# A change to a kernel

A Trainium2 kernel in Tile. Each change is traced through the code before it is run; then its result is given, and at the end why.

## The inputs

The reference program's inputs, by name, type and shape:

~~~text
L0_attn_x: float32 [16, 512, 128]
L0_attn_qkv_w: float32 [384, 128]
L0_attn_qkv_b: float32 [384]
L0_attn_proj_w: float32 [128, 128]
L0_attn_proj_b: float32 [128]
L0_ffn_router_w: float32 [160, 128]
L0_ffn_expert_bias: float32 [160]
L0_ffn_w_gate: float32 [160, 64, 128]
L0_ffn_w_down: float32 [160, 128, 64]
L0_ffn_w_gate_shared: float32 [64, 128]
L0_ffn_w_down_shared: float32 [128, 64]
L0_c: float32 [16, 128]
L0_wmod: float32 [128, 768]
~~~

## The kernel

This version passes the check below.

~~~python
from contextlib import ExitStack
from collections import deque
from types import SimpleNamespace
import concourse.bass as bass
import concourse.tile as tile
from concourse import mybir
from concourse._compat import with_exitstack
FP = mybir.dt.float32
BF = mybir.dt.bfloat16
I32 = mybir.dt.int32
AF = mybir.ActivationFunctionType
ALU = mybir.AluOpType
AX = mybir.AxisListType
PSUM = bass.MemoryType.PSUM
SA, CA, GA, SB, CB, GB = range(6)
NB = 16
S = 512
D = 128
P = 128
NBLK = S // P
H = 16
HD = 8
HP = 32
GH = P // HP
NG = H // GH
NREP = 4
MROW = 96
VW = 168
E = 160
I = 64
NC = E * I // P
GROUPS = (2, 3, 3, 2, 2, 2, 1, 1)
TOPK = 8
FAR = 1e30
LAG = 3
PACE, RATE = 1.3, 2.3
AFTER, LATER, AHEAD, SLACK = 0.8, 3.0, 3.0, 3.0
URGENT = 3
EPS = 1e-5
TOPK_EPS = 1e-9
ROUTED = 2.5
SCALE = HD ** -0.5
def slot_blocks(batches):
    return TOPK * NBLK * batches + NC
NKM = slot_blocks(max(GROUPS))
def spare(batches):
    return 8 if batches > 1 else 6
def heads_of(v):
    return v[:, :, 0 : H * (HD + 1)].rearrange("p n (h e) -> p n h e", e=HD + 1)
@with_exitstack
def block_kernel(ctx: ExitStack, tc: tile.TileContext, t: dict, out: bass.AP):
    nc = tc.nc
    PE, SP = mybir.EngineType.PE, mybir.EngineType.SP
    ctx.enter_context(
        tc.manual_schedule(engines={PE, SP, mybir.EngineType.Activation, mybir.EngineType.DVE})
    )
    const = ctx.enter_context(tc.tile_pool(name="const", bufs=1))
    sb = ctx.enter_context(tc.tile_pool(name="sb", bufs=1))
    now = SimpleNamespace(ps=None, pairs=3)
    steps = Steps()
    vec, act = Counted(nc.vector, steps, "vec"), Counted(nc.scalar, steps, "act")
    def load(name, shape, dt=FP, rows=False, pool=const):
        dst = pool.tile(shape, dt, tag=name, name=name)
        nc.sync.dma_start(out=dst, in_=t[name].partition_broadcast(P) if rows else t[name])
        return dst
    def mm(out_, lhsT, rhs, start=True, stop=True, share=1):
        steps.last = nc.tensor.matmul(out_, lhsT=lhsT, rhs=rhs, start=start, stop=stop).ins
        n = 1
        for d in rhs.shape[1:]:
            n *= d
        steps.work(max(n, 64) * (4 if rhs.dtype == FP else 1) / share / 2400)
    def turned(out_, in_, ident):
        steps.last = nc.tensor.transpose(out_, in_, ident).ins
        steps.work(0.11 if in_.dtype == FP else 0.06)
    xs = {}
    def fetch_x(b):
        xs[b] = sb.tile([P, NBLK, D], FP, tag="x", name="x", bufs=5)
        nc.sync.dma_start(out=xs[b], in_=t["x"][b].rearrange("(n p) d -> p n d", p=P))
    fetch_x(0)
    with tc.tile_pool(name="pmod", bufs=1, space=PSUM) as pp, tc.tile_pool(
        name="smod", bufs=1
    ) as sp:
        mod = modulation(nc, t, const, pp, sp)
        wproj = load("wprojT", [D, D])
        bv, bproj = load("bv", [D, 1], pool=sp), load("bproj", [D, 1], pool=sp)
        bias_e = load("bias_e", [1, E], pool=sp)
        gated = const.tile([D, NB], FP, tag="gated", name="gated")
        pb_ = pp.tile([D, 1], FP)
        mm(pb_, wproj, bv)
        nc.vector.tensor_tensor(bproj, pb_, bproj, ALU.add)
        nc.vector.tensor_scalar(gated, mod[:, GA, :], bproj, None, ALU.mult)
        bias3 = const.tile([3, E], BF, tag="bias3", name="bias3")
        three_ = sp.tile([1, 3, E], BF)
        nc.vector.tensor_copy(three_[:, 0, :], bias_e)
        nc.vector.tensor_tensor(bias_e, bias_e, three_[:, 0, :], ALU.subtract)
        nc.vector.tensor_copy(three_[:, 1, :], bias_e)
        nc.vector.tensor_tensor(three_[:, 2, :], bias_e, three_[:, 1, :], ALU.subtract)
        for i in range(3):
            nc.sync.dma_start(out=bias3[i : i + 1, :], in_=three_[:, i, :])
    attn = ExitStack()
    sa = attn.enter_context(tc.tile_pool(name="attn", bufs=1))
    now.ps = attn.enter_context(tc.tile_pool(name="attn_ps", bufs=1, space=PSUM))
    c = SimpleNamespace(
        ident=load("ident", [P, P]),
        wqk=load("wqk", [D, 2, 2, D], pool=sa),
        bqk=load("bqk", [D, 2, 2], pool=sa),
        turn=load("turn", [D, 2, S], pool=sa),
        wv=load("wvT", [D, D], pool=sa),
        identb=load("identb", [P, P], BF),
        mask_q=load("mask_q", [P, 2, P], BF, pool=sa),
        mask_k=load("mask_k", [P, 2, P], BF, pool=sa),
        wproj=wproj,
        onesb=load("onesb", [P, P], BF),
    )
    def load_rest():
        c.wrout = load("wroutT", [D, E])
        c.wgs = load("wgsT", [D, I])
        c.wds = load("wdsT", [I, D])
        c.ones = load("ones", [P, 1])
        c.earlier = load("earlier", [P, P], BF)
        c.high = load("high", [P, E])
        c.half = load("half", [2, P], BF)
        c.many = load("many", [1, P], BF)
        c.pairs = load("pairs", [NC, 2, NC])
        c.spread = load("spread", [NC, 2, E])
        c.table = load("table", [P, 2, NKM])
    eps = const.tile([P, 1], FP, tag="eps", name="eps")
    nc.vector.memset(eps, EPS)
    minus = const.tile([P, 1], FP, tag="minus", name="minus")
    nc.vector.memset(minus, -1.0)
    zeros = const.tile([P, 2, D], FP, tag="zeros", name="zeros")
    nc.vector.memset(zeros, 0.0)
    def bank2():
        return now.ps.tile([P, 2, S], FP, tag="s", name="s", bufs=now.pairs)
    def bank(shape=None, dt=FP):
        return now.ps.tile(shape or [P, S], dt, tag="o", name="o", bufs=1)
    stat = const.tile([P, 2, NB * NBLK, 2], FP, tag="stat", name="stat")
    def moments(kind, b, blocks):
        for j in blocks:
            six = sb.tile([P, 6], FP, tag="six", name="six", bufs=2)
            vec.bn_stats(six, xs[b][:, j, :])
            vec.bn_aggr(stat[:, kind, b * NBLK + j, :], six)
    def invert(kind, b):
        s = stat[:, kind, b * NBLK : (b + 1) * NBLK, 1]
        act.activation(s, s, AF.Ln, bias=eps)
        act.activation(s, s, AF.Exp, scale=-0.5)
    def offsets(kind, b):
        m = stat[:, kind, b * NBLK : (b + 1) * NBLK, 0]
        s = stat[:, kind, b * NBLK : (b + 1) * NBLK, 1]
        vec.scalar_tensor_tensor(m, m, -1.0, s, ALU.mult, ALU.mult)
    def normalize(y, kind, b):
        for j in range(NBLK):
            n = b * NBLK + j
            act.activation(
                y[:, j, :],
                xs[b][:, j, :],
                AF.Identity,
                bias=stat[:, kind, n, 0:1],
                scale=stat[:, kind, n, 1:2],
            )
    NO_SYNC = mybir.DependencyInfo(mybir.DependencyClass.NoSync, mybir.DependencyReason.DATA)
    SYNC = mybir.DependencyInfo(mybir.DependencyClass.Sync, mybir.DependencyReason.DATA)
    behind = []
    def in_order(ins):
        if behind:
            tc.add_manual_dep(ins, behind[-1].name, NO_SYNC, reason="order of issue")
        behind.append(ins)
    def paced(ins):
        if steps.last is not None:
            tc.add_manual_dep(ins, steps.last.name, SYNC, reason="pace")
        in_order(ins)
    def side(op, *args):
        in_order(getattr(nc.gpsimd, op)(*args).ins)
        return LATER
    reps = []
    for i in range(NREP):
        pair = [
            sa.tile([P, GH, S], BF, tag=f"{side_}rep{i}", name=f"{side_}rep{i}") for side_ in "qk"
        ]
        for rep in pair:
            (in_order(nc.gpsimd.memset(rep, 0.0).ins) if i else nc.vector.memset(rep, 0.0))
        ones_ = pair[1][MROW : MROW + 3]
        (in_order(nc.gpsimd.memset(ones_, 1.0).ins) if i else nc.vector.memset(ones_, 1.0))
        reps.append(pair)
    vs = [sa.tile([P, NBLK, VW], FP, tag=f"v{i}", name=f"v{i}") for i in range(3)]
    for v in vs:
        in_order(nc.gpsimd.memset(v, 0.0).ins)
        in_order(nc.gpsimd.memset(heads_of(v)[:, :, :, HD : HD + 1], 1.0).ins)
    parts = [tc.dram_tile([2, NG, 3 * HD, GH * S], BF, name=f"parts{i}") for i in range(3)]
    done = {}
    def prepare(b):
        for j in range(0, NBLK, 2):
            moments(0, b, (j, j + 1))
            yield
        invert(0, b)
        yield
        offsets(0, b)
        yield
        xn = sa.tile([P, NBLK, D], FP, tag="xn", name="xn")
        normalize(xn, 0, b)
        yield
        pt = bank2()[:, 0, :]
        for j in range(NBLK):
            turned(pt[:, j * P : (j + 1) * P], xn[:, j, :], c.ident)
        hT = sa.tile([D, S], FP, tag="hT", name="hT")
        act.activation(
            hT, pt, AF.Identity, bias=mod[:, SA, b : b + 1], scale=mod[:, CA, b : b + 1]
        )
        for work in (rotate(b, 0, hT), rotate(b, 1, hT), values(b, hT)):
            steps.add(3, work, AFTER)
        yield
    def rotate(b, side_, hT):
        pq = bank2()
        rot = sa.tile([P, 2, S], FP, tag="rot", name="rot", bufs=2)
        for n in range(2):
            mm(pq[:, n, :], c.wqk[:, n, side_, :], hT)
        for n in range(2):
            vec.scalar_tensor_tensor(
                rot[:, n, :],
                pq[:, n, :],
                c.bqk[:, n, side_ : side_ + 1],
                c.turn[:, n, :],
                ALU.add,
                ALU.mult,
            )
        yield
        r = rot[:, 0, :]
        vec.tensor_tensor(r, r, rot[:, 1, :], ALU.add)
        three = sa.tile([P, 3, S], BF, tag="three", name="three", bufs=2)
        act.copy(three[:, 0, :], r)
        yield
        yield side("tensor_tensor", r, r, three[:, 0, :], ALU.subtract)
        act.copy(three[:, 1, :], r)
        yield
        yield side("tensor_tensor", three[:, 2, :], r, three[:, 1, :], ALU.subtract)
        to = parts[b % 3]
        for i in range(3):
            if side_ == 0:
                out_ = to[0].rearrange("g (d i) t -> (g d) i t", i=3)[:, i, :]
            else:
                out_ = to[1][:, HD * i : HD * (i + 1), :]
            nc.sync.dma_start(out=out_, in_=three[:, i, :])
        done[b] = done.get(b, 0) + 1
    def values(b, hT):
        pv = bank2()[:, 0, :].rearrange("p (j d) -> p j d", d=D)
        for j in range(NBLK):
            mm(pv[:, j, :], hT[:, j * P : (j + 1) * P], c.wv)
        act.copy(
            heads_of(vs[b % 3])[:, :, :, 0:HD], pv.rearrange("p j (h d) -> p j h d", d=HD)
        )
        done[b] = done.get(b, 0) + 1
        yield
    def fetch(gg):
        b, g = divmod(gg, NG)
        q, k = (rep[0 : 9 * HD].rearrange("r h t -> r (h t)") for rep in reps[gg % NREP])
        of = parts[b % 3]
        nc.sync.dma_start(out=k, in_=of[1, g].unsqueeze(1).broadcast_to([3 * HD, 3, GH * S]))
        for j in range(3):
            nc.sync.dma_start(out=q[3 * HD * j : 3 * HD * (j + 1)], in_=of[0, g])
    def scores(gg, heads, spans, keys):
        q, k = reps[gg % NREP]
        s = bank2().rearrange("p a t -> p (a t)").rearrange("p (h t) -> p h t", h=len(heads))
        n_bank = len(heads) // 2
        for a, h in enumerate(heads):
            for m, (i, c0) in enumerate(spans):
                first = m == 0 and a % n_bank == 0
                blk = slice(i * P, (i + 1) * P)
                if keys:
                    mm(s[:, a, c0 : c0 + S - P * i], k[:, h, blk], q[:, h, i * P : S], first, False)
                else:
                    n = P * (i + 1)
                    mm(
                        s[:, a, c0 : c0 + n], q[0:MROW, h, blk], k[0:MROW, h, 0:n], first, False
                    )
        mask = c.mask_k if keys else c.mask_q
        for a in range(2):
            if len(heads) == 4:
                c0 = 0 if keys else P
                mm(s[:, 2 * a : 2 * a + 2, c0 : c0 + P], c.identb, mask, False, True)
            elif len(spans) == 2:
                c0 = 0 if keys else 2 * P
                to = s[:, a, c0 : c0 + 2 * P].rearrange("p (n t) -> p n t", n=2)
                mm(to, c.identb, mask, False, True)
            else:
                c0 = 0 if keys else S - P
                mm(s[:, a, c0 : c0 + P], c.identb, mask[:, 0, :], False, True)
        return s
    mins = {}
    def maxima(gg, heads, spans):
        if gg not in mins:
            mins[gg] = sa.tile([P, NBLK, GH], FP, tag="mins", name="mins", bufs=3)
        s = scores(gg, heads, spans, False)
        for i, c0 in spans:
            vec.tensor_reduce(
                mins[gg][:, i, heads.start : heads.stop],
                s[:, :, c0 : c0 + P * (i + 1)],
                AX.X,
                ALU.max,
                negate=True,
            )
    MAXIMA = (
        (range(0, 2), ((3, 0),)),
        (range(2, 4), ((3, 0),)),
        (range(0, 2), ((2, 0), (0, 3 * P))),
        (range(2, 4), ((2, 0), (0, 3 * P))),
        (range(0, 4), ((1, 0),)),
    )
    def shift(gg):
        m = mins.pop(gg)
        ms = sa.tile([P, NBLK, 3, GH], BF, tag="ms", name="ms", bufs=2)
        vec.tensor_copy(ms[:, :, 0, :], m)
        vec.tensor_tensor(m, m, ms[:, :, 0, :], ALU.subtract)
        vec.tensor_copy(ms[:, :, 1, :], m)
        vec.tensor_tensor(ms[:, :, 2, :], m, ms[:, :, 1, :], ALU.subtract)
        yield "o"
        pm = bank([3 * GH, S], BF)
        for j in range(NBLK):
            turned(pm[:, j * P : (j + 1) * P], ms[:, j].rearrange("p i h -> p (i h)"), c.identb)
        mT = sa.tile([3 * GH, S], BF, tag="mT", name="mT", bufs=2)
        act.copy(mT, pm)
        nc.sync.dma_start(out=reps[gg % NREP][0][MROW : MROW + 3], in_=mT)
        shifted.add(gg)
    shifted = set()
    WEIGHTS = {0: (0, 0), 3: (1, 0), 1: (1, P), 2: (2, 0)}
    EXPS = (
        (range(0, 2), ((0, 0),)),
        (range(2, 4), ((0, 0),)),
        (range(0, 2), ((3, 0), (1, P))),
        (range(2, 4), ((3, 0), (1, P))),
        (range(0, 4), ((2, 0),)),
    )
    pts = [
        sa.tile([P, GH, n], FP, tag=f"pT{i}", name=f"pT{i}") for i, n in enumerate((S, S, 2 * P))
    ]
    def exponentials(gg, heads, spans):
        s = scores(gg, heads, spans, True)
        pT = pts[WEIGHTS[spans[0][0]][0]]
        act.activation(pT[:, heads.start : heads.stop, :], s, AF.Exp, scale=SCALE)
    def weighted(gg, i, av):
        b, g = divmod(gg, NG)
        which, c0 = WEIGHTS[i]
        for r in range(GH):
            at = (GH * g + r) * (HD + 1)
            mm(
                av[HP * r : HP * (r + 1), i * P : S],
                vs[b % 3][:, i, at : at + HP],
                pts[which][:, r, c0 : c0 + S - P * i],
                i == 0,
                i == 2,
                share=GH,
            )
    def collect(g, avs, att):
        pt = bank()
        for j in range(NBLK):
            turned(pt[:, j * P : (j + 1) * P], avs[:, j * P : (j + 1) * P], c.ident)
        wide_ = pt.rearrange("p (j h d) -> p j h d", j=NBLK, d=HP)
        rs = sb.tile([P, NBLK, GH], FP, tag="rs", name="rs")
        vec.reciprocal(rs, wide_[:, :, :, HD])
        n = HD * GH
        vec.tensor_tensor(
            att[:, :, g * n : (g + 1) * n].rearrange("p j (h d) -> p j h d", d=HD),
            wide_[:, :, :, 0:HD],
            rs.unsqueeze(3).broadcast_to([P, NBLK, GH, HD]),
            ALU.mult,
        )
    def project(b, att):
        pt = bank2()[:, 0, :]
        for j in range(NBLK):
            turned(pt[:, j * P : (j + 1) * P], att[:, j, :], c.ident)
        aT = sb.tile([D, S], FP, tag="gT", name="aT")
        act.copy(aT, pt)
        yield
        py = bank2()[:, 0, :]
        mm(py, c.wproj, aT)
        yT = sb.tile([D, S], FP, tag="gT", name="yT")
        act.activation(
            yT, py, AF.Identity, bias=gated[:, b : b + 1], scale=mod[:, GA, b : b + 1]
        )
        yield
        pt = bank2()[:, 0, :]
        for j in range(NBLK):
            turned(pt[:, j * P : (j + 1) * P], yT[:, j * P : (j + 1) * P], c.ident)
        vec.tensor_tensor(xs[b], xs[b], pt.rearrange("p (j d) -> p j d", d=D), ALU.add)
        nc.sync.dma_start(out=rest[b], in_=xs[b])
    rest = [tc.dram_tile([P, NBLK, D], FP, name=f"rest{b}") for b in range(NB)]
    rows = [tc.dram_tile([P, NBLK, D], FP, name=f"rows{b}") for b in range(NB)]
    keys = [tc.dram_tile([P, NBLK, E], FP, name=f"keys{b}") for b in range(NB)]
    chosen = [tc.dram_tile([P, NBLK, E], BF, name=f"chosen{b}") for b in range(NB)]
    somes = const.tile([1, len(GROUPS)], I32, tag="somes", name="somes")
    class Group:
        def __init__(self, g):
            self.g, self.size, self.first = g, GROUPS[g], sum(GROUPS[:g])
            self.tb = NBLK * self.size
            self.nk = slot_blocks(self.size)
            self.nq = self.nk // 4
            self.idx = sb.tile([P, self.tb, TOPK], I32, tag=f"idx{g}", name="idx")
            self.pid = sb.tile([1, self.nq, 9], I32, tag=f"pid{g}", name="pid")
            self.some = somes[:, g : g + 1]
            self.m, self.before = [], []
            self.hide = tc.dram_tile([2, self.nk * P], BF, name=f"hide{g}")
            self.xg = tc.dram_tile([self.nk * P, D], FP, name=f"xg{g}")
            self.yg = tc.dram_tile([self.nk * P, D], FP, name=f"yg{g}")
        def clear(self, k):
            to = self.xg
            if k < 0:
                to, k = self.yg[4 * P * (self.nq - spare(self.size)) :, :], -4 - k
            view = to.rearrange("(p n) d -> p n d", p=P)[:, k : k + 4, :]
            nc.sync.dma_start(
                out=view.rearrange("p (a n) d -> p a n d", a=2),
                in_=zeros.unsqueeze(1).broadcast_to([P, 2, 2, D]),
            )
    def route(gr, i):
        b = gr.first + i
        moments(1, b, range(NBLK))
        yield
        invert(1, b)
        yield
        offsets(1, b)
        yield
        h = sb.tile([P, NBLK, D], FP, tag="h", name="h")
        normalize(h, 1, b)
        xs.pop(b)
        yield
        pt = bank2()[:, 0, :]
        for j in range(NBLK):
            turned(pt[:, j * P : (j + 1) * P], h[:, j, :], c.ident)
        hT = sb.tile([D, S], FP, tag="hT2", name="hT2")
        act.activation(
            hT, pt, AF.Identity, bias=mod[:, SB, b : b + 1], scale=mod[:, CB, b : b + 1]
        )
        steps.add(3, shifted_rows(b, h), AFTER)
        yield
        pl = bank2()[:, :, 0 : 2 * E]
        for j in range(NBLK):
            to = pl[:, j // 2, j % 2 * E : (j % 2 + 1) * E]
            mm(to, hT[:, j * P : (j + 1) * P], c.wrout, j % 2 == 0, False)
            mm(to, c.onesb[0:3, :], bias3, False, j % 2 == 1)
        key = sb.tile([P, NBLK, E], FP, tag="prob", name="prob")
        act.activation(
            key.rearrange("p (a j) e -> p a (j e)", a=2), pl, AF.Exp, scale=-1.0
        )
        act.activation(key, key, AF.Identity, bias=minus, scale=-1.0)
        yield
        nc.sync.dma_start(out=keys[b], in_=key)
        top = sb.tile([P, NBLK, TOPK], FP, tag="top", name="top")
        marked = sb.tile([P, NBLK, E], FP, tag="marked", name="marked")
        for j in range(NBLK):
            vec.max(top[:, j, :], key[:, j, :])
            vec.match_replace(
                out=marked[:, j, :],
                in_to_replace=top[:, j, :],
                in_values=key[:, j, :],
                imm_value=1.0,
            )
            if j % 2:
                yield
        m = sb.tile([P, NBLK, E], BF, tag="m", name="m", bufs=max(GROUPS) + 2)
        vec.tensor_scalar(m, marked, 0.0, None, ALU.is_gt)
        nc.sync.dma_start(out=chosen[b], in_=m)
        gr.m.append(m)
        yield
        before = sb.tile([P, E], BF, tag="before", name="before", bufs=max(GROUPS) + 3)
        if i == 0:
            vec.memset(before, 0.0)
            gr.before.append(before)
            before = sb.tile([P, E], BF, tag="before", name="before", bufs=max(GROUPS) + 3)
        two = sb.tile([P, 2, E], BF, tag="two", name="two")
        vec.tensor_tensor(two, m[:, 0:2, :], m[:, 2:4, :], ALU.add)
        vec.tensor_tensor(two[:, 0, :], two[:, 0, :], two[:, 1, :], ALU.add)
        vec.tensor_tensor(before, gr.before[-1], two[:, 0, :], ALU.add)
        gr.before.append(before)
    rows_there = set()
    def shifted_rows(b, h):
        pr = bank2()[:, 0, 0 : 2 * D].rearrange("p (n d) -> p n d", d=D)
        for n, kind in enumerate((SB, CB)):
            mm(pr[:, n, :], mod[:, kind, b : b + 1].broadcast_to([D, P]), c.ident)
        row = sb.tile([P, 2, D], FP, tag="row", name="row")
        act.copy(row, pr)
        yield
        full = [P, NBLK, D]
        side("tensor_tensor", h, h, row[:, 1:2, :].broadcast_to(full), ALU.mult)
        yield side("tensor_tensor", h, h, row[:, 0:1, :].broadcast_to(full), ALU.add) + 1.5
        nc.sync.dma_start(out=rows[b], in_=h)
        rows_there.add(b)
    def place(gr):
        tmp = lambda shape, dt, tag: sb.tile(shape, dt, tag=tag, name=tag)
        nk = gr.nk
        pc = bank2()[:NC, 0, 0:2]
        for a in range(2):
            mm(
                pc[:, a : a + 1],
                gr.before[-1].rearrange("p (k a) -> p a k", a=2)[:, a, :],
                c.onesb[:, 0:1],
            )
        num = tmp([NC, 6], FP, "num")
        whole = tmp([NC, 1], I32, "whole")
        vec.tensor_copy(num[:, 0:1], pc[:, 0:1])
        vec.tensor_tensor(num[:, 1:2], num[:, 0:1], pc[:, 1:2], ALU.add)
        vec.tensor_scalar(whole, num[:, 1:2], float(P - 1), None, ALU.add)
        vec.tensor_scalar(whole, whole, 7, None, ALU.arith_shift_right)
        vec.tensor_scalar(num[:, 2:3], whole, 1.0, None, ALU.max)
        blocks, slots = c.table[:, 0, :nk], c.table[:, 1, :nk]
        yield
        pe = bank2()[:NC, 0, 0:2]
        for a in range(2):
            mm(pe[:, a : a + 1], c.pairs[:, a, :], num[:, 2:3])
        edge = tmp([NC, 2], FP, "edge")
        vec.tensor_copy(edge, pe)
        vec.tensor_scalar(num[:, 3:4], edge[:, 0:1], float(P), None, ALU.mult)
        vec.tensor_tensor(num[:, 4:5], num[:, 0:1], num[:, 3:4], ALU.add)
        vec.tensor_tensor(num[:, 5:6], num[:, 1:2], num[:, 3:4], ALU.add)
        yield
        pb = bank2()[0:1, 0, 0:E]
        for n, col in enumerate((3, 0)):
            mm(pb, num[:, col : col + 1], c.spread[:, n, :], n == 0, n == 1)
        first = tmp([1, 2, E], I32, "first")
        digits = tmp([1, 2, E], BF, "digits")
        vec.tensor_scalar(first[:, 0, :], pb, 1.0, None, ALU.add)
        vec.tensor_scalar(first[:, 1, :], first[:, 0, :], 255, None, ALU.bitwise_and)
        vec.tensor_scalar(first[:, 0, :], first[:, 0, :], 8, None, ALU.logical_shift_right)
        vec.tensor_copy(digits, first)
        yield
        for i in range(gr.size):
            while gr.first + i not in rows_there:
                yield
            m = gr.m[i]
            eight = tmp([P, NBLK, TOPK], FP, "eight")
            key = tmp([P, NBLK, E], FP, "key")
            pk = bank2()[:, :, 0 : 2 * E]
            for j in range(NBLK):
                terms = [(c.onesb, gr.before[i]), (c.earlier, m[:, j, :])]
                terms += [(c.onesb, m[:, e, :]) for e in range(j)]
                terms += [(c.many, digits[:, 0, :]), (c.onesb[0:1, :], digits[:, 1, :])]
                for n, (w, r) in enumerate(terms):
                    to = pk[:, j // 2, j % 2 * E : (j % 2 + 1) * E]
                    mm(to, w, r, j % 2 == 0 and n == 0, j % 2 == 1 and n == len(terms) - 1)
            vec.tensor_tensor(
                key.rearrange("p (a j) e -> p a (j e)", a=2),
                pk,
                m.rearrange("p (a j) e -> p a (j e)", a=2),
                ALU.mult,
            )
            yield
            for j in range(NBLK):
                vec.max(eight[:, j, :], key[:, j, :])
            yield
            at = gr.idx[:, NBLK * i : NBLK * (i + 1), :]
            low = tmp([P, 2, NBLK, TOPK], I32, "low")
            vec.tensor_scalar(at, eight, 1.0, None, ALU.subtract)
            vec.tensor_scalar(low[:, 0], at, P - 1, 2, ALU.bitwise_and, ALU.logical_shift_left)
            vec.tensor_scalar(low[:, 1], at, 7, 3, ALU.logical_shift_right, ALU.bitwise_and)
            vec.tensor_scalar(at, at, -4 * P, None, ALU.bitwise_and)
            vec.tensor_tensor(at, at, low[:, 0], ALU.add)
            vec.tensor_tensor(at, at, low[:, 1], ALU.add)
            scatters.append((gr, i))
            yield
        pair = tmp([NC, 2, NKM], FP, "of")
        ended, of = pair[:, 0, :nk], pair[:, 1, :nk]
        vec.tensor_scalar(ended, blocks[:NC, :], edge[:, 1:2], None, ALU.is_ge)
        vec.tensor_scalar(of, blocks[:NC, :], edge[:, 0:1], None, ALU.is_ge)
        vec.tensor_tensor(of, of, ended, ALU.subtract)
        yield
        pp_ = bank2()[0:1, 0, 0:nk]
        mm(pp_, c.ones[:NC, :], ended)
        pid = gr.pid[:, : gr.nq, :]
        four = pp_.rearrange("o (q j) -> o q j", j=4)
        n0 = nk - 4 * spare(gr.size)
        vec.tensor_scalar(gr.some, pp_[:, n0 : n0 + 1], float(NC), None, ALU.is_lt)
        vec.tensor_scalar(pid[:, :, 1:5], four, float(NC - 1), None, ALU.min)
        vec.tensor_scalar(pid[:, :, 0:1], four[:, :, 0:1], float(NC - 4), None, ALU.min)
        vec.tensor_tensor(
            pid[:, :, 5:9],
            pid[:, :, 1:5],
            pid[:, :, 0:1].broadcast_to([1, gr.nq, 4]),
            ALU.subtract,
        )
        yield
        yield "o"
        lim = tmp([P, NKM, 2], FP, "lim")[:, :nk, :]
        for a in range(2):
            pl = bank([P, nk])
            mm(pl, num[:, 4 + a : 5 + a].broadcast_to([NC, P]), of)
            vec.tensor_tensor(lim[:, :, a], pl, slots, ALU.is_gt)
            yield "o"
        vec.tensor_tensor(lim[:, :, 1], lim[:, :, 1], lim[:, :, 0], ALU.subtract)
        flat = tmp([P, 2 * NKM], BF, "flat")[:, : 2 * nk]
        vec.tensor_scalar(
            flat, lim.rearrange("p n a -> p (n a)"), 1.0, FAR, ALU.subtract, ALU.mult
        )
        yield "o"
        pa = bank([P, -(-2 * NKM // P) * P], BF)
        for n, c0 in enumerate(range(0, 2 * nk, P)):
            k = min(P, 2 * nk - c0)
            turned(pa[:k, n * P : (n + 1) * P], flat[:, c0 : c0 + k], c.identb)
            hide = sb.tile([P, P], BF, tag="hide", name="hide", bufs=2)
            vec.tensor_copy(hide[:k], pa[:k, n * P : (n + 1) * P])
            for a in range(2):
                nc.sync.dma_start(
                    out=gr.hide[a, c0 * I : (c0 + k) * I].rearrange("(n s) -> n s", s=P),
                    in_=hide[a:k:2],
                )
        yield
    scatters = deque()
    next_rows = deque()
    def look_ahead():
        if scatters:
            gr, i = scatters.popleft()
            h = sb.tile([P, NBLK, D], FP, tag="hs", name="hs", bufs=2)
            nc.sync.dma_start(out=h, in_=rows[gr.first + i])
            next_rows.append((gr, i, h))
    def scattering():
        while True:
            while not next_rows:
                look_ahead()
                yield None
            gr, i, h = next_rows.popleft()
            look_ahead()
            for j in range(NBLK):
                for k in range(TOPK):
                    s = nc.gpsimd.indirect_dma_start(
                        out=gr.xg,
                        out_offset=bass.IndirectOffsetOnAxis(
                            ap=gr.idx[:, NBLK * i + j, k : k + 1], axis=0
                        ),
                        in_=h[:, j, :],
                        in_offset=None,
                    ).ins
                    tc.declare_no_dep(s, group=f"scatter{gr.g}", reason="every slot once")
                    tc.add_to_no_dep_group(f"scatter{gr.g}", s)
                    paced(s)
                    left[gr.g] -= 1
                    yield s
    left = [GROUPS[g] * NBLK * TOPK for g in range(len(GROUPS))]
    moe = SimpleNamespace(sb=None)
    class Quad:
        def __init__(self, gr, q):
            self.gr, self.q = gr, q
            self.rows = slice(4 * q * P, 4 * (q + 1) * P)
            self.alone = False
        def numbers(self, engine, at, n, top):
            return nc.values_load_multi_w_load_instructions(
                self.gr.pid[0:1, self.q, at : at + n],
                engines=[engine],
                min_val=0,
                max_val=top,
                skip_runtime_bounds_check_because="it counts pairs, and is clipped",
            )[1]
        ALONE = {"xs": "a", "xT": "b", "su": "a", "wd": "c", "wq": "d", "y": "b"}
        def tile(self, shape, tag, bufs):
            if self.alone:
                return moe.sb.tile(shape, FP, tag=self.ALONE.get(tag, "alone_" + tag), name=tag)
            return moe.sb.tile(shape, FP, tag=tag, name=tag, bufs=bufs)
        def load(self):
            self.xs = self.tile([P, 4, D], "xs", 4)
            nc.sync.dma_start(
                out=self.xs, in_=self.gr.xg[self.rows, :].rearrange("(p n) d -> p n d", n=4)
            )
        def load_hide(self):
            if self.q % 2 == 0:
                two = moe.sb.tile([2, 2, S], BF, tag="hides", name="hides", bufs=3)
                at = slice(4 * P * self.q, 4 * P * (self.q + 2))
                nc.sync.dma_start(
                    out=two, in_=self.gr.hide[:, at].rearrange("a (n s) -> a n s", s=S)
                )
                self.hide, self.other.hide = two[:, 0, :], two[:, 1, :]
        def load_down(self):
            (p0,) = self.numbers(SP, 0, 1, NC - 4)
            self.wd = self.tile([P, 4, D], "wd", 4)
            nc.sync.dma_start(out=self.wd, in_=t["wdT"][:, bass.ds(p0, 4), :])
        def turn(self):
            pt = now.ps.tile([P, S], FP, tag="turn", name="turn", bufs=2)
            for j in range(4):
                turned(pt[:, j * P : (j + 1) * P], self.xs[:, j, :], c.ident)
            self.xT = self.tile([P, S], "xT", 3)
            act.copy(self.xT, pt)
        def fetch_up(self):
            self.wq = self.tile([P, 4, P], "wq", 3)
            for engine, copy, at in (
                (mybir.EngineType.Activation, act.copy, 0),
                (mybir.EngineType.DVE, vec.tensor_copy, 2),
            ):
                for j, pid in enumerate(self.numbers(engine, 1 + at, 2, NC - 1), at):
                    copy(
                        self.wq[:, j, :], wg[:, bass.ds(pid, 1), :].rearrange("p o n -> p (o n)")
                    )
        def up(self):
            pu = now.ps.tile([P, S], FP, tag="up", name="up", bufs=2)
            for j in range(4):
                to = pu[:, j * P : (j + 1) * P]
                mm(
                    to,
                    self.wq[:, j, :],
                    self.xT[:, j * P : (j + 1) * P],
                    j == 0,
                    False,
                )
            mm(pu, c.half, self.hide, False, True)
            self.u = self.tile([P, S], "su", 3)
            act.activation(self.u, pu, AF.Silu)
        def name_down(self):
            self.at = self.numbers(PE, 5, 4, 3)
        def down(self):
            py = now.ps.tile([P, S], FP, tag="down", name="down")
            for j in range(4):
                mm(
                    py[:, j * D : (j + 1) * D],
                    self.u[:, j * P : (j + 1) * P],
                    self.wd[:, bass.ds(self.at[j], 1), :].rearrange("p o n -> p (o n)"),
                )
            y = self.tile([P, 4, D], "y", 2)
            act.copy(y.rearrange("p n d -> p (n d)"), py)
            nc.sync.dma_start(
                out=self.gr.yg[self.rows, :].rearrange("(p n) d -> p n d", n=4), in_=y
            )
    def spare_quads(gr):
        some = nc.values_load_multi_w_load_instructions(
            gr.some, min_val=0, max_val=1,
            skip_runtime_bounds_check_because="it is the result of a comparison",
        )[1][0]
        with tc.If(some != 0):
            for q in range(gr.nq - spare(gr.size), gr.nq):
                quad = Quad(gr, q)
                quad.alone = True
                quad.hide = moe.sb.tile([2, S], BF, tag="alone_hide", name="hide")
                nc.sync.dma_start(out=quad.hide, in_=gr.hide[:, 4 * P * q : 4 * P * (q + 1)])
                for stage in ("load", "load_down", "fetch_up", "turn", "up", "name_down", "down"):
                    getattr(quad, stage)()
    residual = {}
    weighing, weighed = [], []
    def shared_expert(b):
        xr = moe.sb.tile([P, NBLK, D], FP, tag="xr", name="xr", bufs=3)
        nc.sync.dma_start(out=xr, in_=rest[b])
        h = moe.sb.tile([P, NBLK, D], FP, tag="hr", name="hr")
        nc.sync.dma_start(out=h, in_=rows[b])
        yield 3 * LATER
        yield "o"
        pg = bank([P, D])
        mm(pg, mod[:, GB, b : b + 1].broadcast_to([D, P]), c.ident)
        gate = moe.sb.tile([P, D], FP, tag="gate", name="gate", bufs=4)
        act.copy(gate, pg)
        yield "o"
        pt = bank()
        for j in range(NBLK):
            turned(pt[:, j * P : (j + 1) * P], h[:, j, :], c.ident)
        hT = moe.sb.tile([D, S], FP, tag="hrT", name="hrT")
        act.copy(hT, pt)
        wdg = moe.sb.tile([I, D], FP, tag="wdg", name="wdg")
        vec.tensor_tensor(wdg, c.wds, gate[0:I, :], ALU.mult)
        yield "o"
        ph = bank()[:I, :]
        mm(ph, c.wgs, hT)
        us = moe.sb.tile([I, S], FP, tag="us", name="us")
        act.activation(us, ph, AF.Silu)
        yield "o"
        py = bank([P, NBLK, D])
        for j in range(NBLK):
            mm(py[:, j, :], us[:, j * P : (j + 1) * P], wdg)
        vec.tensor_tensor(xr, xr, py, ALU.add)
        residual[b] = [xr, gate, None]
        weighing.append(b)
        steps.add(1, weights(b), AFTER)
    def weights(b):
        while len(weighed) < weighing.index(b):
            yield
        key = moe.sb.tile([P, NBLK, E], FP, tag="wkey", name="wkey")
        nc.sync.dma_start(out=key, in_=keys[b])
        m = moe.sb.tile([P, NBLK, E], BF, tag="wm", name="wm")
        nc.sync.dma_start(out=m, in_=chosen[b])
        yield LATER
        base = moe.sb.tile([P, NBLK, E], FP, tag="base", name="base")
        vec.tensor_tensor(base, m, c.high.unsqueeze(1).broadcast_to([P, NBLK, E]), ALU.mult)
        eight = moe.sb.tile([P, 2, NBLK, TOPK], FP, tag="weight8", name="weight8")
        yield
        bits = key.bitcast(I32)
        digit = moe.sb.tile([P, NBLK, E], I32, tag="digit", name="digit")
        both = digit.bitcast(FP)
        for n, (by, mask) in enumerate(((16, 0x7FFF), (0, 0xFFFF))):
            vec.tensor_scalar(digit, bits, by, mask, ALU.logical_shift_right, ALU.bitwise_and)
            vec.tensor_tensor(both, base, digit, ALU.add)
            yield
            for j in range(NBLK):
                vec.max(eight[:, n, j, :], both[:, j, :])
                if j % 2:
                    yield
        two = moe.sb.tile([P, 2, NBLK, TOPK], I32, tag="two8", name="two8")
        vec.tensor_copy(two, eight)
        vec.tensor_scalar(two, two, 0xFFFF, None, ALU.bitwise_and)
        vec.tensor_scalar(two[:, 0], two[:, 0], 16, None, ALU.logical_shift_left)
        vec.tensor_tensor(two[:, 0], two[:, 0], two[:, 1], ALU.bitwise_or)
        w = moe.sb.tile([P, NBLK, TOPK], FP, tag="w", name="w", bufs=3)
        vec.reciprocal(w, two[:, 0].bitcast(FP))
        rs = moe.sb.tile([P, NBLK], FP, tag="sum8", name="sum8")
        vec.tensor_reduce(rs, w, AX.X, ALU.add)
        vec.tensor_scalar(rs, rs, TOPK_EPS, None, ALU.add)
        vec.reciprocal(rs, rs)
        vec.tensor_scalar(rs, rs, ROUTED, None, ALU.mult)
        vec.tensor_tensor(w, w, rs.unsqueeze(2).broadcast_to([P, NBLK, TOPK]), ALU.mult)
        residual[b][2] = w
        weighed.append(b)
    gathers, sums = deque(), deque()
    def gathering():
        while True:
            while not gathers:
                yield None
            gr, i, j = gathers.popleft()
            got = moe.sb.tile([P, TOPK, D], FP, tag="got", name="got", bufs=LAG + 2)
            for k in range(TOPK):
                s = nc.gpsimd.indirect_dma_start(
                    out=got[:, k, :],
                    out_offset=None,
                    in_=gr.yg,
                    in_offset=bass.IndirectOffsetOnAxis(
                        ap=gr.idx[:, NBLK * i + j, k : k + 1], axis=0
                    ),
                ).ins
                paced(s)
                yield s
            sums.append((gr, i, j, got))
    def combine(gr, i, j, got):
        b = gr.first + i
        xr, gate, w = residual[b]
        vec.tensor_tensor(
            got, got, w[:, j, :].unsqueeze(2).broadcast_to([P, TOPK, D]), ALU.mult
        )
        for n in (4, 2, 1):
            vec.tensor_tensor(got[:, 0:n, :], got[:, 0:n, :], got[:, n : 2 * n, :], ALU.add)
        vec.tensor_tensor(got[:, 0, :], got[:, 0, :], gate, ALU.mult)
        vec.tensor_tensor(xr[:, j, :], xr[:, j, :], got[:, 0, :], ALU.add)
        if j == NBLK - 1:
            nc.sync.dma_start(out=out[b].rearrange("(n p) d -> p n d", p=P), in_=xr)
    NGG = NB * NG
    groups = [Group(g) for g in range(len(GROUPS))]
    clears = deque((gr, k) for gr in groups for k in range(0, gr.nk, 4))
    clears.extend((gr, -4 - 4 * k) for gr in groups for k in range(spare(gr.size)))
    wg = const.tile([D, NC, P], FP, tag="wg", name="wg")
    placed, atts, collected = set(), {}, set()
    def stream(*sources):
        return next((s for s in map(next, sources) if s is not None), None)
    scatter = scattering()
    class Pacer:
        def __init__(self, pace, *sources):
            self.pace, self.sources, self.due = pace, sources, steps.now
        def __call__(self):
            while steps.now >= self.due:
                self.due = max(self.due, steps.now - 4 * self.pace) + self.pace
                if stream(*self.sources) is None:
                    break
    def collecting(gg, avs):
        b, g = divmod(gg, NG)
        if g == 0:
            atts[b] = sb.tile([P, NBLK, D], FP, tag="att", name="att")
        collect(g, avs, atts[b])
        collected.add(gg)
        if g == NG - 1:
            steps.add(2, projecting(b), AFTER)
        yield
    def projecting(b):
        yield from project(b, atts.pop(b))
        (gr,) = (gr for gr in groups if gr.first <= b < gr.first + gr.size)
        steps.add(3, routing(gr, b - gr.first), AFTER)
    def routing(gr, i):
        yield from route(gr, i)
        if i == gr.size - 1:
            steps.add(2, placing(gr), AFTER)
    def placing(gr):
        while gr.g and gr.g - 1 not in placed:
            yield
        yield from place(gr)
        placed.add(gr.g)
    def need(there):
        while not there():
            if not steps.tick():
                steps.skip()
    class Behind:
        gg = av = None
    behind_ = Behind()
    def late(i):
        gg, av = behind_.gg, behind_.av
        if gg is None:
            return
        weighted(gg, i, av)
        if i == 2:
            need(lambda: gg == 0 or gg - 1 in collected)
            avs = sb.tile([P, S], FP, tag="avs", name="avs")
            act.copy(avs, av)
            steps.add(1, collecting(gg, avs), steps.behind() + AFTER, "o")
    def attend(gg, pacer):
        def e(n):
            return lambda: exponentials(gg, *EXPS[n])
        def m(n):
            return lambda: gg + 2 < NGG and maxima(gg + 2, *MAXIMA[n])
        def shift_next():
            if gg + 2 < NGG:
                steps.add(0, shift(gg + 2), steps.behind())
        def w(i):
            return lambda: late(i)
        def first():
            behind_.gg, behind_.av = gg, now.ps.tile([P, S], FP, tag="av", name="av")
            weighted(gg, 0, behind_.av)
        order = (m(0), e(0), m(1), e(1), w(1), m(2), w(3), e(2), m(3), w(2), m(4), e(3), e(4), first)
        need(lambda: gg in shifted)
        for n, item in enumerate(order):
            item()
            if n == 10:
                shift_next()
            if n % 3 == 1 and clears:
                gr, k = clears.popleft()
                gr.clear(k)
            steps.tick()
            pacer()
        if gg + NREP < NGG:
            need(lambda: done.get((gg + NREP) // NG) == 3)
            fetch(gg + NREP)
    nc.scalar.preload_act_table_set("natural_log_exp_and_others")
    fetch_x(1)
    fetch_x(2)
    load_rest()
    steps.add(3, prepare(0))
    need(lambda: done.get(0) == 3)
    fetch(0)
    fetch(1)
    steps.add(3, prepare(1))
    for gg in range(2):
        for heads, spans in MAXIMA:
            maxima(gg, heads, spans)
            steps.tick()
        steps.add(0, shift(gg), steps.behind())
        if gg == 0:
            fetch(2)
            fetch(3)
    need(lambda: done.get(1) == 3)
    pacer = Pacer(PACE, scatter)
    for gg in range(NGG):
        b, g = divmod(gg, NG)
        if g == 0 and b + 2 < NB:
            steps.add(3, prepare(b + 2))
        if g == 2 and b + 3 < NB:
            need(lambda: b < 2 or b - 2 not in xs)
            fetch_x(b + 3)
        attend(gg, pacer)
        k = (gg - 41) // 2
        if gg % 2 and 0 <= k < 8:
            sl = slice(k * NC // 8, (k + 1) * NC // 8)
            nc.sync.dma_start(out=wg[:, sl, :], in_=t["wgT"][:, sl, :])
    for i in (1, 3, 2):
        late(i)
        steps.tick()
    for gr, k in clears:
        gr.clear(k)
    attn.close()
    moe.sb = ctx.enter_context(tc.tile_pool(name="moe", bufs=1))
    now.ps = ctx.enter_context(tc.tile_pool(name="moe_ps", bufs=1, space=PSUM))
    now.pairs = 1
    gather = gathering()
    owed = 0.0
    quads = [Quad(gr, q) for gr in groups for q in range(gr.nq - spare(gr.size))]
    for even, odd in zip(quads[::2], quads[1::2]):
        even.other, odd.other = odd, even
    shares = deque((gr.first + i) for gr in groups for i in range(gr.size))
    shared_last, gathered_last = None, -1
    def prepare_sums():
        nonlocal shared_last, gathered_last
        if gathers:
            gathered_last = gathers[0][0].first + gathers[0][1]
        if shares and shares[0] <= gathered_last + 1 and (
            shared_last is None or shared_last in residual
        ):
            shared_last = shares.popleft()
            steps.add(1, shared_expert(shared_last))
    def add_up(most):
        while len(sums) > most:
            b = sums[0][0].first + sums[0][1]
            while b not in residual or residual[b][2] is None:
                prepare_sums()
                if not steps.tick():
                    steps.skip()
            combine(*sums.popleft())
    for i in range(-3, len(quads) + 5):
        for stage, q in (
            ("load", i + 3),
            ("load_hide", i),
            ("load_down", i - 1),
            ("fetch_up", i),
            ("turn", i),
            ("up", i - 2),
            ("name_down", i - 3),
            ("down", i - 4),
        ):
            if not 0 <= q < len(quads):
                continue
            quad = quads[q]
            if stage == "load" and quad.q == 0:
                need(lambda: quad.gr.g in placed)
                while left[quad.gr.g]:
                    stream(scatter)
            getattr(quad, stage)()
            if stage == "down" and quad.q == quad.gr.nq - spare(quad.gr.size) - 1:
                spare_quads(quad.gr)
                gathers.extend((quad.gr, k, j) for k in range(quad.gr.size) for j in range(NBLK))
        prepare_sums()
        steps.tick()
        owed += RATE
        while owed >= 1.0:
            owed = owed - 1.0 if stream(scatter, gather) is not None else 0.0
        add_up(LAG)
    while stream(gather) is not None:
        steps.tick()
        add_up(2)
        prepare_sums()
    add_up(0)
class Counted:
    def __init__(self, engine, steps, name):
        self.engine, self.steps, self.name = engine, steps, name
        self.rate, self.fixed = (960, 0.15) if name == "vec" else (1200, 0.22)
    def __getattr__(self, op):
        def call(*args, **kwargs):
            n = 1
            for a in (*args, *kwargs.values()):
                k = 1
                for d in getattr(a, "shape", ())[1:]:
                    k *= d
                n = max(n, k)
            us = n / self.rate * (6 if op == "reciprocal" else 1) + self.fixed
            self.steps.follow(self.name, us)
            return getattr(self.engine, op)(*args, **kwargs)
        return call
class Steps:
    def __init__(self):
        self.now = self.free = 0.0
        self.ends = {"vec": 0.0, "act": 0.0}
        self.all, self.last = [], None
    def work(self, us):
        self.now = max(self.now + us, *(e - AHEAD for e in self.ends.values()))
    def follow(self, name, us):
        self.ends[name] = max(self.ends[name], self.now + 0.3) + us
    def behind(self):
        return max(0.0, max(self.ends.values()) - self.now)
    def add(self, rank, steps, delay=0.0, kind=None):
        self.all.append([rank, self.now + delay, kind, steps])
        self.all.sort(key=lambda s: s[0])
    def tick(self, most=2):
        ran = 0
        for s in list(self.all):
            if ran == most:
                break
            if s[1] > self.now or (s[2] == "o" and self.free > self.now):
                continue
            if s[0] > URGENT and self.behind() > SLACK and self.now - s[1] < 1:
                continue
            what = next(s[3], self)
            after = self.now + self.behind()
            if s[2] == "o":
                self.free = after + 0.3
            if what is self:
                self.all.remove(s)
            else:
                s[1] = after + (what if isinstance(what, float) else AFTER)
                s[2] = what if what == "o" else None
            ran += 1
        return ran
    def skip(self):
        self.now = max(
            self.now + 0.1, min(max(s[1], self.free if s[2] else 0.0) for s in self.all)
        )
def modulation(nc, t, const, pp, sp):
    cT = sp.tile([D, NB], FP, name="cT")
    wmod = sp.tile([D, 6 * D], FP, name="wmod")
    nc.sync.dma_start(out=cT, in_=t["cT"])
    nc.sync.dma_start(out=wmod, in_=t["wmod"])
    mod = const.tile([D, 6, NB], FP, tag="mod", name="mod")
    sc = sp.tile([D, NB], FP)
    nc.scalar.activation(sc, cT, AF.Silu)
    pm = pp.tile([D, 6, NB], FP)
    for k in range(6):
        nc.tensor.matmul(
            pm[:, k, :], lhsT=wmod[:, k * D : (k + 1) * D], rhs=sc, start=True, stop=True
        )
    nc.vector.tensor_copy(mod, pm)
    for k in (CA, CB):
        nc.vector.tensor_scalar(mod[:, k, :], mod[:, k, :], 1.0, None, ALU.add)
    for k in (GA, GB):
        g = mod[:, k, :]
        sign = sp.tile([D, NB], FP)
        nc.vector.tensor_scalar(sign, g, 0.0, 2.0, ALU.is_ge, ALU.mult)
        nc.vector.tensor_scalar(sign, sign, 1.0, None, ALU.subtract)
        mag = sp.tile([D, NB], FP)
        nc.vector.tensor_scalar(mag, g, -1.0, None, ALU.mult)
        nc.vector.tensor_tensor(mag, mag, g, ALU.max)
        nc.vector.tensor_scalar(mag, mag, 0.25, None, ALU.max)
        nc.vector.tensor_tensor(g, sign, mag, ALU.mult)
    return mod
_OUT = (NB, S, D)
def _dims():
    import numpy as np
    return np.tile(np.repeat(np.arange(HD), GH), NG)
def _constants():
    import ml_dtypes
    import numpy as np
    bf = ml_dtypes.bfloat16
    half = HD // 2
    freqs = np.float32(1.0) / np.float32(10000.0) ** (
        np.arange(half, dtype=np.float32) / np.float32(half)
    )
    angles = np.arange(S, dtype=np.float32)[:, None] * freqs[None, :].astype(np.float32)
    cos, sin = np.cos(angles).T, np.sin(angles).T
    turn = np.stack(
        [
            np.concatenate([cos, cos])[_dims()],
            np.concatenate([-sin, sin])[_dims()],
        ],
        1,
    )
    above = np.triu(np.ones((P, P), np.float32), k=1) * np.float32(-1e30)
    pair, expert = np.arange(NC), np.arange(E)
    slot, block = np.arange(P), np.arange(NKM)
    return {
        "turn": turn.astype(np.float32),
        "ident": np.eye(P, dtype=np.float32),
        "onesb": np.ones((P, P), bf),
        "ones": np.ones((P, 1), np.float32),
        "earlier": np.triu(np.ones((P, P)), k=1).astype(bf),
        "pairs": np.stack(
            [pair[:, None] < pair[None, :], pair[:, None] <= pair[None, :]], 1
        ).astype(np.float32),
        "spread": np.stack(
            [pair[:, None] == expert // 2, (pair[:, None] == expert // 2) & (expert % 2 == 1)], 1
        ).astype(np.float32),
        "table": np.stack(
            [np.tile(block, (P, 1)), slot[:, None] + P * block[None, :]], 1
        ).astype(np.float32),
        "identb": np.eye(P, dtype=np.float32).astype(bf),
        "mask_q": np.stack([above, above], 1).astype(bf),
        "mask_k": np.stack([above.T, above.T], 1).astype(bf),
        "many": np.full((1, P), 256, bf),
        "high": np.tile((expert + 1) * 65536.0, (P, 1)).astype(np.float32),
        "half": np.repeat(np.eye(2), I, 1).astype(bf),
    }
def kernel(**inputs):
    import numpy as np
    import concourse.bacc as bacc
    from concourse.bass_utils import run_bass_kernel_spmd
    a = {k.removeprefix("L0_"): np.asarray(v) for k, v in inputs.items()}
    order = np.arange(D).reshape(NG, GH, HD).transpose(0, 2, 1).reshape(D)
    both = np.stack([order, order ^ (HD // 2)])
    wqk = a["attn_qkv_w"][: 2 * D].reshape(2, D, D)[:, both]
    bqk = a["attn_qkv_b"][: 2 * D].reshape(2, D)[:, both]
    arrays = {
        "x": a["attn_x"],
        "cT": a["c"].T,
        "wmod": a["wmod"],
        "wqk": wqk.transpose(3, 1, 0, 2),
        "bqk": bqk.transpose(2, 1, 0),
        "wvT": a["attn_qkv_w"][2 * D :].T,
        "bv": a["attn_qkv_b"][2 * D :].reshape(D, 1),
        "wprojT": a["attn_proj_w"].T,
        "bproj": a["attn_proj_b"].reshape(D, 1),
        "wroutT": a["ffn_router_w"].T,
        "bias_e": a["ffn_expert_bias"].reshape(1, E),
        "wgsT": a["ffn_w_gate_shared"].T,
        "wdsT": a["ffn_w_down_shared"].T,
        "wgT": a["ffn_w_gate"].transpose(2, 0, 1).reshape(D, NC, P),
        "wdT": a["ffn_w_down"].transpose(0, 2, 1).reshape(NC, P, D).transpose(1, 0, 2),
    }
    arrays |= _constants()
    nc = bacc.Bacc("TRN2", target_bir_lowering=False, num_devices=1)
    given, aps = {}, {}
    for name, v in arrays.items():
        v = np.ascontiguousarray(v)
        given[f"in_{name}"] = v
        aps[name] = nc.dram_tensor(
            f"in_{name}", v.shape, mybir.dt.from_np(v.dtype), kind="ExternalInput"
        ).ap()
    out = nc.dram_tensor("out", _OUT, FP, kind="ExternalOutput").ap()
    with tile.TileContext(nc) as tc:
        block_kernel(tc, aps, out)
    r = run_bass_kernel_spmd(nc, [given], core_ids=[0])
    return r.results[0]["out"]
~~~

## The check

Each version is built for the chip and then run in the instruction-level simulator with its race detector on. The run must end, and the outputs must be finite and agree with the reference within bounds. A version can fail by a data race, a semaphore race, a deadlock, NaN or inf, wrong values, a read of memory that it has not written, or a refusal by the build. The simulator fills memory that was never written with NaN and refuses most reads of bytes that still belong to an earlier tile. Tile gives a tile its slot at its first write; tiles of one tag take their slots in the order in which the code first writes them, while other ready work may be reordered; a deadlock over slots is found when the kernel is built.

## Change 1, to the kernel above

~~~diff
--- before.py
+++ after.py
@@ -29,11 +29,11 @@
 E = 160
 I = 64
 NC = E * I // P
-GROUPS = (2, 3, 3, 2, 2, 2, 1, 1)
+GROUPS = (4, 4, 2, 2, 1, 1, 1, 1)
 TOPK = 8
 FAR = 1e30
 LAG = 3
-PACE, RATE = 1.3, 2.3
+PACE, RATE = 1.05, 2.4
 AFTER, LATER, AHEAD, SLACK = 0.8, 3.0, 3.0, 3.0
 URGENT = 3
 EPS = 1e-5
~~~

### Trace

1. Hunk 1, first line: `GROUPS` becomes (4, 4, 2, 2, 1, 1, 1, 1). It alters `NKM`, `nk`, `nq`, the shapes of `idx`, `pid`, `table`, `of`, `lim` and `flat`, the DRAM tiles per group, the `bufs` of `m` and `before`, and the PSUM views in `place`. Second line: `PACE` 1.05 and `RATE` 2.4 alter how often scatters and gathers are issued.

2. Batches: the sum is 16 = `NB`, still eight groups. `slot_blocks`: size 4 gives 208, size 2 gives 144, size 1 gives 112. `nq` is 52, 36, 28; less the spare 8, 8, 6 leaves 44, 28, 22. All are even, so `zip(quads[::2], quads[1::2])` never joins two groups.

3. Do the PSUM views still fit? `pp_` takes 208 floats of 512. `bank([P, nk])` takes 832 bytes. `pa` needs ceil(416/128)·128 = 512 bf16, 1024 bytes. Its chunks at size 4 are 128, 128, 128, 32; the last writes `hide[0:32]`, and 416·64 = 26624 = 208·128 fills `gr.hide` exactly. This closes.

4. Is a count lost in bf16? `before` reaches at most 4·4 = 16 per partition and expert. The high digit is at most 26624/256 = 104, and the low digit at most 255. Both are exact.

5. Can `m` or `before` deadlock? `m` has 4 + 2 = 6 slots; batch 6 takes batch 0's slot, three batches after batch 3 starts `place`, whose first loop trip reads `m[0]` last. `before` has 7; group 0 takes 5, group 1's zero tile and batch 4 the next two, and batch 5 takes a slot of group 0, whose zero tile is also read last in the first trip. The margin in batches is the former one (5 and 6 slots with size 3). No cycle shows.

6. Faster pacing: `paced` still ties each scatter to the last PE instruction, and `while left[quad.gr.g]` drains all scatters before the first load. `sums` is still bounded by `add_up(LAG)`, with five `got` slots. Only the interleaving moves.

7. SBUF growth per partition: `m` +1280, `before` +320, `of` +256, `lim` +256, `flat` +128, `table` +256, in all 2496 bytes. `idx` stays 2048. The sum of `nq` stays 288, so `pid` is unchanged. All the growth sits in `const` and `sb`, which stay open to the end. Is there room?

8. `const`, in bytes: `wg` 40960, `table` 1664, `spread` 1280, `zeros` 1024, `stat` 1024, `wroutT`, `high` and `pairs` 1920, `wprojT`, `ident` and `wdsT` 1536, `identb`, `onesb`, `earlier`, `half`, `many` and `wgsT` 1536, `mod` 384, `bias3` 320, `gated` 64, and four small ones 128. Sum 51840.

9. `sb`: `x` 10240; `pid` 10368, or 10496 padded to 32; `idx` 2048; `gT`, `avs`, `att`, `h`, `hT2` 10240; `prob`, `marked`, `key` 7680; `m` 7680; `before` 2240; `hs` 4096; `of` and `lim` 3328; `flat` 832; `first` and `digits` 1920; `two` 640; `row` 1024; `hide` 512; `low` 256; `top` and `eight` 256; small ones 224. Sum 63712 padded. With `const`: 115552.

10. Attention phase: `reps` 32768, `pts` 20480, `rot` 8192, `vs` 8064, `three` 6144, `turn` 4096, `xn`, `hT`, `wqk` and `mT` 8192, the rest 1952. Sum 89888, total 205440, which fits.

11. `moe` phase: quad tiles 19·2048 = 38912, `hides` 6144, the alone tags a to d 8192, `alone_hide` 1024, `xr` 6144, `hr`, `hrT` and `us` 6144, `gate` 2048, `wdg` 512, `wkey`, `base` and `digit` 7680, `wm` 1280, `weight8` and `two8` 512, `w` 384, `sum8` 32, `got` 20480. Sum 99488.

12. Total now 115552 + 99488 = 215040 bytes. The Trainium skill's SBUF page gives 224 KiB less 16 KiB of DMA scratch, about 208 KiB or 212992 bytes. The former kernel comes to 212544, under by 448, which agrees with its passing. The changed one is over by 2048.

13. The counts, PSUM and slot orders hold. The `moe` pool does not fit beside the grown `sb` and `const`, and that falls at allocation, on every schedule. The forecast is a refusal for lack of SBUF; the doubt is in the approximate limit.

Verdict before the run: the build refuses it (chance of passing: 14 in 100).

### Result

The version was refused by the build.

~~~text
ValueError: Not enough space for pool "moe" with 97.15625 kb per partition, max_allocated=0 in MemoryType.SB. There was 95 kb per partition left
  Pool allocated at kernel.py:951
  line 1175, in kernel: block_kernel(tc, aps, out)
~~~

## Trying a fix

Steps 7 to 12 found this fault. The message's 97.15625 kb for pool "moe" is the 99488 bytes of step 11; the 95 kb left is 97280 bytes. The shortfall is 2208 bytes, 160 more than step 12's 2048. A repair must free that much without touching the groups, for example from tiles in `place` whose lives do not overlap.

~~~diff
--- before.py
+++ after.py
@@ -577,5 +577,5 @@
         yield
         yield "o"
-        lim = tmp([P, NKM, 2], FP, "lim")[:, :nk, :]
+        lim = tmp([P, NKM, 2], FP, "key")[:, :nk, :]
         for a in range(2):
             pl = bank([P, nk])
@@ -584,5 +584,5 @@
             yield "o"
         vec.tensor_tensor(lim[:, :, 1], lim[:, :, 1], lim[:, :, 0], ALU.subtract)
-        flat = tmp([P, 2 * NKM], BF, "flat")[:, : 2 * nk]
+        flat = tmp([P, 2 * NKM], BF, "first")[:, : 2 * nk]
         vec.tensor_scalar(
             flat, lim.rearrange("p n a -> p (n a)"), 1.0, FAR, ALU.subtract, ALU.mult
~~~

`lim` (1664 bytes) moves into the 2560 bytes of `key`, and `flat` (832) into the 1280 of `first`. That frees 2496 bytes against 2208, a margin of 288. Each earlier tile has its last read in `place` before the later one is written, and `placing` runs the groups one after another, so every slot wait points backwards. The risk left is a fault of the larger groups that the refusal hid. Chance of passing: 83 in 100.

The patched version passed the check.

The run confirms that the pools now fit and that the check finds no deadlock or wrong value with the shared slots; the patched version was not run on a chip. The two hunks were not tested apart. The patch cures the fault and keeps the whole change. The next group's `first` now waits until the transposes have read `flat`. In the order of the code it already follows the `hide` copies on the Vector engine, and the last of these needs the last transpose, so in that order the new wait adds nothing. `flat` could instead take the slot "of", whose last read also comes before it is written.

## Why change 1 failed

The deciding rule, that all open pools must fit in the partition together, comes from the message. `const` and `sb` are still open when `moe.sb` is entered after `attn.close()`, so what `max(GROUPS)` adds to them is taken from the room of `moe`. Before the change 288 bytes were spare, and that protected these lines.

On a chip. The build refuses this version, so no program exists and nothing reaches a chip.

The trace in hindsight. The forecast was right, for the right cause. Steps 7 to 12 decided it. Step 12 is false in two margins. "over by 2048" should be 2208, and "under by 448" should be 288. Whether the missing 160 bytes lie in the limit or in an allocation is not shown. The result settles the doubt in step 13 as to whether the build refuses, but not the exact limit. The patched version keeps the groups and the pacing, and its pass agrees with the slot orders of step 5 and the interleaving of step 6.

To carry over. When a change enlarges tile widths or `bufs`, here through the maximum of a size list, add up in bytes the pools that stay open together in each phase. Here 2496 bytes of growth met 288 bytes of room.
